# A change to a kernel

A Trainium2 kernel in Tile for eight cores. Each change is traced through the code before it is run; then its result is given, and at the end why.

## The inputs

From the reference program:

~~~python
kernel_name = 'mk_macaron_d1_jaxref_r8_7b21a2'
_drawn_inputs = setup_float32
def setup_float32(seed: int=0):
    np.random.seed(seed)
    _w = jnp.asarray
    def _L0_attn_setup():
        import jax, jax.numpy as jnp
        import numpy as np
        HIDDEN = 256
        N_HEADS = 16
        N_KV_HEADS = 4
        HEAD_DIM = 128
        THETA = 10000.0
        MASK_NEG = -2.3819763e+38
        def apply_rotary_emb(x, theta=THETA):
            B, S, H, D = x.shape
            half = D // 2
            freqs = 1.0 / theta ** (jnp.arange(0, D, 2, dtype=jnp.float32) / D)
            ang = jnp.arange(S, dtype=jnp.float32)[:, None] * freqs[None, :]
            cos = jnp.cos(ang)[None, :, None, :]
            sin = jnp.sin(ang)[None, :, None, :]
            xf = x.astype(jnp.float32)
            x1, x2 = (xf[..., :half], xf[..., half:])
            real = x1 * cos - x2 * sin
            imag = x1 * sin + x2 * cos
            return jnp.concatenate([real, imag], axis=-1).astype(x.dtype)
        key = jax.random.key(0)
        k1, k2, k3 = jax.random.split(key, 3)
        B, S = (2, 256)
        lim_qkv = 1.0 / np.sqrt(HIDDEN)
        lim_o = 1.0 / np.sqrt(N_HEADS * HEAD_DIM)
        x = jax.random.normal(k1, (B, S, HIDDEN), dtype=jnp.float32)
        Wqkv = jax.random.uniform(k2, (HIDDEN, (N_HEADS + 2 * N_KV_HEADS) * HEAD_DIM), minval=-lim_qkv, maxval=lim_qkv, dtype=jnp.float32)
        Wo = jax.random.uniform(k3, (N_HEADS * HEAD_DIM, HIDDEN), minval=-lim_o, maxval=lim_o, dtype=jnp.float32)
        return {'x': x, 'Wqkv': Wqkv, 'Wo': Wo}
    _L0_attn_in = _L0_attn_setup()
    def _L0_ffn_setup():
        import jax, jax.numpy as jnp
        import numpy as np
        B, T, D, F, E, K = (2, 128, 256, 96, 16, 2)
        key = jax.random.key(0)
        k0, k1, k2, k3, k4 = jax.random.split(key, 5)
        scale = 0.02
        return {'x': jax.random.normal(k0, (B, T, D), dtype=jnp.float32), 'router_w': jax.random.normal(k1, (D, E), dtype=jnp.float32) * scale, 'gate_w': jax.random.normal(k2, (E, D, F), dtype=jnp.float32) * scale, 'up_w': jax.random.normal(k3, (E, D, F), dtype=jnp.float32) * scale, 'down_w': jax.random.normal(k4, (E, F, D), dtype=jnp.float32) * scale}
    _L0_ffn_in = _L0_ffn_setup()
    _d = {'L0_attn_x': _L0_attn_in['x'], 'L0_attn_Wqkv': _L0_attn_in['Wqkv'], 'L0_attn_Wo': _L0_attn_in['Wo'], 'L0_ffn_router_w': _L0_ffn_in['router_w'], 'L0_ffn_gate_w': _L0_ffn_in['gate_w'], 'L0_ffn_up_w': _L0_ffn_in['up_w'], 'L0_ffn_down_w': _L0_ffn_in['down_w']}
    _x0 = _d['L0_attn_x']
    _d['L0_attn_x'] = jax.random.normal(jax.random.fold_in(jax.random.key(0), 1), (4, 512, 256), dtype=_x0.dtype)
    del _x0
    return _d
def setup_float32(seed=0):
    import zlib
    import numpy as np
    out = dict(_drawn_inputs(seed))
    spreads = {}
    factors = {'L0_ffn_router_w': 8.0,
     'L0_ffn_gate_w': 7.789,
     'L0_ffn_up_w': 7.719,
     'L0_ffn_down_w': 7.69}
    for name, (base, spread) in spreads.items():
        noise = np.random.default_rng([zlib.crc32(name.encode()), seed]).standard_normal(out[name].shape)
        drawn = base * np.exp(spread * noise) if base else spread * noise
        out[name] = jnp.asarray(drawn.astype(out[name].dtype))
    for name, factor in factors.items():
        out[name] = (out[name] * factor).astype(out[name].dtype)
    return out
def setup_inputs():
    return {k: jnp.asarray(v).astype(jnp.bfloat16) for k, v in setup_float32(0).items()}
~~~

## The kernel

This version passes the check below.

~~~python
import numpy as np
import ml_dtypes
from concourse import mybir, bass
from concourse.libnrt import PhysicalAddress
import concourse.replica_groups as rg
dt = mybir.dt
A = mybir.ActivationFunctionType
OP = mybir.AluOpType
F32, F16, BF = dt.float32, dt.float16, dt.bfloat16
PSUM = bass.MemoryType.PSUM
ENG = mybir.EngineType
def input_shard_spec():
    return {"L0_attn_x": (("core_a", "core_b"), None, None)}
def _tables():
    half = 64
    fr = 1.0 / 10000.0 ** (np.arange(0, 128, 2, dtype=np.float64) / 128)
    cs = np.zeros((2, 128, 2, 256), np.float32)
    bias = np.zeros((2, 128, 2), np.float32)
    for h in range(2):
        pos = np.concatenate([h * 128 + np.arange(128), (3 - h) * 128 + np.arange(128)])
        ang = (pos[None, :].astype(np.float32) * fr[:, None].astype(np.float32)).astype(np.float64)
        c, s = np.cos(ang), np.sin(ang)
        cs[h, :half, 0] = c
        cs[h, half:, 0] = c
        cs[h, :half, 1] = -s
        cs[h, half:, 1] = s
        bias[h, :, 0] = 0.0 if h == 1 else -1e30
        bias[h, :, 1] = 0.0 if h == 0 else -1e30
    sel = np.zeros((16, 4, 128), np.float32)
    for j in range(4):
        for p in range(128):
            e = 4 * j + p // 32
            sel[e, j, p] = 0.25
    perm = np.zeros((128, 128), np.float32)
    for d in range(128):
        perm[(d + 64) % 128, d] = 1.0
    return (cs.astype(ml_dtypes.bfloat16), bias, sel.astype(np.float16), np.eye(128, dtype=np.float16),
            perm.astype(ml_dtypes.bfloat16))
def kernel(tc, ins, outs):
    nc = tc.nc
    x = ins["L0_attn_x"]
    wqkv_d, wo_d = ins["L0_attn_Wqkv"], ins["L0_attn_Wo"]
    rw_d, gw_d, uw_d, dw_d = (ins["L0_ffn_" + n] for n in ("router_w", "gate_w", "up_w", "down_w"))
    out = outs[0]
    cs_n, bias_n, sel_n, id_n, perm_n = _tables()
    cs_d = nc.inline_tensor(cs_n, name="rope_cs")
    bias_d = nc.inline_tensor(bias_n, name="part_bias")
    sel_d = nc.inline_tensor(sel_n, name="sel_tab")
    perm_d = nc.inline_tensor(perm_n, name="perm_tab")
    id_d = nc.inline_tensor(id_n, name="ident_tab")
    from contextlib import ExitStack
    with ExitStack() as es:
        cst = es.enter_context(tc.tile_pool(name="cst", bufs=1))
        sm = es.enter_context(tc.tile_pool(name="sm", bufs=4))
        wk = es.enter_context(tc.tile_pool(name="wk", bufs=3))
        ps = es.enter_context(tc.tile_pool(name="ps", bufs=8, space=PSUM))
        gw = cst.tile([128, 2, 1536], BF, name="gw")
        uw = cst.tile([128, 2, 1536], BF, name="uw")
        def load_gu(eng, w, wd, j, k):
            eng.dma_start(out=w[:, k, j * 384:(j + 1) * 384].rearrange("d (e f) -> d e f", e=4),
                          in_=wd[4 * j:4 * j + 4, k * 128:(k + 1) * 128, :].rearrange("e d f -> d e f"))
        wz = cst.tile([128, 512], BF, name="wz")
        nc.vector.memset(wz[:], 0.0)
        hv = nc.vector.partition_id() % 2
        gat = [cst.tile([128, 8, 256], BF, name="gat%d" % t) for t in range(2)]
        for t in range(2):
            nc.vector.memset(gat[t][:], 0.0)
        xb4 = cst.tile([128, 4, 256], BF, name="xb4")
        xsrc = x[0].rearrange("(a p) d -> p a d", p=128)
        nc.sync.dma_start(out=xb4[:, 0:2], in_=xsrc[:, 0:2])
        nc.scalar.dma_start(out=xb4[:, 2:4], in_=xsrc[:, 2:4])
        ident = cst.tile([128, 128], F16, name="ident")
        nc.scalar.dma_start(out=ident[:], in_=id_d[:])
        load_gu(nc.sync, gw, gw_d, 0, 0)
        load_gu(nc.scalar, gw, gw_d, 0, 1)
        load_gu(nc.sync, uw, uw_d, 0, 0)
        load_gu(nc.sync, uw, uw_d, 0, 1)
        rw = cst.tile([128, 2, 16], BF, name="rw")
        nc.sync.dma_start(out=rw[:], in_=rw_d.rearrange("(k p) e -> p k e", p=128))
        for j in range(1, 4):
            for (w, wd) in ((gw, gw_d), (uw, uw_d)):
                for k in range(2):
                    load_gu(nc.sync, w, wd, j, k)
            if j == 1:
                sel = cst.tile([16, 4, 128], F16, name="sel")
                nc.sync.dma_start(out=sel[:], in_=sel_d[:])
        hh = nc.sync.partition_id() % 2
        dw = cst.tile([128, 12, 256], BF, name="dw")
        nc.sync.dma_start(out=dw[:].rearrange("p (j c) d -> p j c d", c=3),
                          in_=dw_d.rearrange("e f d -> (e f) d").rearrange("(j p c) d -> p j c d", j=4, c=3))
        wqkv = cst.tile([128, 2, 3072], BF, name="wqkv")
        wsrc = wqkv_d.rearrange("(k p) f -> p k f", p=128)
        nc.sync.dma_start(out=wqkv[:, :, 2048:3072], in_=wsrc[:, :, 2048:3072])
        nc.sync.dma_start(out=wqkv[:, :, 0:1024], in_=wsrc[:, :, 0:1024])
        perm = cst.tile([128, 128], BF, name="perm")
        nc.sync.dma_start(out=perm[:], in_=perm_d[:])
        cs = cst.tile([128, 2, 256], BF, name="cs")
        nc.sync.dma_start(out=cs[:], in_=cs_d[bass.ds(hh, 1)].rearrange("o p a t -> (o p) a t"))
        pb = cst.tile([128, 2], F32, name="pb")
        nc.sync.dma_start(out=pb[:], in_=bias_d[bass.ds(hh, 1)].rearrange("o p a -> (o p) a"))
        nc.sync.dma_start(out=wqkv[:, :, 1024:2048], in_=wsrc[:, :, 1024:2048])
        wo = cst.tile([128, 16, 256], BF, name="wo")
        nc.sync.dma_start(out=wo[:], in_=wo_d.rearrange("(h p) d -> p h d", p=128))
        nhalf = cst.tile([128, 1], F32, name="nhalf")
        nc.gpsimd.memset(nhalf[:], -0.5)
        dmy = cst.tile([128, 1], F32, name="dmy")
        nc.scalar.activation(dmy[:], nhalf[:, 0:1], A.Silu)
        kv = cst.tile([128, 2056], BF, name="kv")
        kvp = cst.tile([128, 2056], BF, name="kvp")
        kT = kv[:, 0:1024].rearrange("p (g t) -> p g t", g=4)
        vA = kv[:, 1024:2056].rearrange("p (t g d) -> p t g d", t=2, g=4)
        kTp = kvp[:, 0:1024].rearrange("p (g t) -> p g t", g=4)
        vAp = kvp[:, 1024:2056].rearrange("p (t g d) -> p t g d", t=2, g=4)
        for t in range(2):
            nc.gpsimd.memset(vA[:, t, :, 128:129], 1.0)
        def mm(shape=(128, 512), d=F32, name="mm"):
            return ps.tile(list(shape), d, name=name, tag="mm")
        def tsl(t):
            return slice(t * 128, (t + 1) * 128)
        xs = [xb4[:, bass.ds(hv, 1)].rearrange("p o d -> p (o d)"),
              xb4[:, bass.ds(3 - hv, 1)].rearrange("p o d -> p (o d)")]
        class Ln:
            def __init__(self, xin, add=None):
                self.x, self.add = xin, add
            def s0(self):
                nc.vector.tensor_tensor(self.x, self.add[0], self.add[1], op=OP.add)
            def s1(self):
                self.st = sm.tile([128, 6], F32, name="st")
                nc.vector.bn_stats(self.st[:], self.x)
            def s2(self):
                self.mv = sm.tile([128, 2], F32, name="mv")
                nc.vector.bn_aggr(self.mv[:], self.st[:])
            def s3(self):
                ve = sm.tile([128, 1], F32, name="ve")
                nc.vector.tensor_scalar(ve[:], self.mv[:, 1:2], 1e-5, None, OP.add)
                self.rs = sm.tile([128, 1], F32, name="rs")
                nc.gpsimd.tensor_tensor(self.rs[:], ve[:], nhalf[:], op=OP.pow)
            def s4(self):
                self.xm = wk.tile([128, 256], F32, name="xm")
                nc.vector.tensor_scalar(self.xm[:], self.x, self.mv[:, 0:1], None, OP.subtract)
            def a(self):
                if self.add:
                    self.s0()
                self.s1(); self.s2(); self.s3(); self.s4()
                return self
            def b(self):
                self.hi = wk.tile([128, 256], F16, name="hi")
                nc.vector.tensor_scalar(self.hi[:], self.xm[:], self.rs[:], None, OP.mult)
                return self
            def c(self):
                self.lo = wk.tile([128, 256], F16, name="lo")
                nc.vector.scalar_tensor_tensor(self.lo[:], self.xm[:], self.rs[:], self.hi[:], OP.mult, OP.subtract)
                return self
        def tpose(src, xT, t, cp):
            tp = mm(shape=(128, 2, 128), d=F16, name="tp")
            for k in range(2):
                nc.tensor.transpose(tp[:, k], src[:, k * 128:(k + 1) * 128], ident[:])
            cp(xT[:, :, tsl(t)], tp[:])
        class Moe:
            def __init__(self, nm):
                self.xT = cst.tile([128, 2, 256], F16, name="xT" + nm)
                self.lT = cst.tile([128, 2, 256], F16, name="lT" + nm)
                self.cT = cst.tile([16, 256], F16, name="cT" + nm)
                self.cb = [cst.tile([128, 4, 128], F16, name="cb%d%s" % (t, nm)) for t in range(2)]
                self.hs = {(t, j): cst.tile([128, 3, 128], F16, name="h%d%d%s" % (t, j, nm))
                           for t in range(2) for j in range(4)}
                self.ln, self.gu, self.su, self.ch = {}, {}, {}, {}
            def t_hi(self, t):
                tpose(self.ln[t].hi, self.xT, t, nc.vector.tensor_copy)
            def t_lo(self, t, cp):
                tpose(self.ln[t].lo, self.lT, t, cp)
            def router(self, tl):
                n = len(tl)
                lg = mm(shape=(128, n, 16), name="lg")
                for q, t in enumerate(tl):
                    i = 0
                    for src in (self.xT, self.lT):
                        for k in range(2):
                            nc.tensor.matmul(lg[:, q], src[:, k, tsl(t)], rw[:, k], start=i == 0, stop=i == 3)
                            i += 1
                m8 = sm.tile([128, n, 8], F32, name="m8_%d" % n)
                for q in range(n):
                    nc.vector.max(m8[:, q], lg[:, q])
                ss = sm.tile([128, n, 1], F32, name="ss%d" % n)
                nc.vector.tensor_tensor(ss[:], m8[:, :, 0:1], m8[:, :, 1:2], op=OP.add)
                z = sm.tile([128, n, 16], F32, name="z%d" % n)
                nc.vector.scalar_tensor_tensor(z[:], lg[:], 2.0, ss[:].broadcast_to([128, n, 16]), OP.mult, OP.subtract)
                th = sm.tile([128, n, 16], F32, name="th%d" % n)
                nc.scalar.activation(th[:], z[:], A.Tanh, scale=0.5)
                mk = sm.tile([128, n, 16], F32, name="mk%d" % n)
                nc.vector.tensor_tensor(mk[:], lg[:], m8[:, :, 1:2].broadcast_to([128, n, 16]), op=OP.is_ge)
                ch = sm.tile([128, n, 16], F16, name="ch%d" % n)
                nc.vector.scalar_tensor_tensor(ch[:], th[:], 1.0, mk[:], OP.add, OP.mult)
                for q, t in enumerate(tl):
                    self.ch[t] = ch[:, q]
            def ctr(self, tl):
                n = len(tl)
                ct = mm(shape=(16, n, 128), d=F16, name="ct")
                for q, t in enumerate(tl):
                    nc.tensor.transpose(ct[:, q], self.ch[t], ident[:])
                nc.vector.tensor_copy(self.cT[:, tl[0] * 128:(tl[-1] + 1) * 128], ct[:].rearrange("p t q -> p (t q)"))
            def cbm(self, t, cp):
                c = mm(shape=(128, 4, 128), name="cp")
                for j in range(4):
                    nc.tensor.matmul(c[:, j], sel[:, j], self.cT[:, tsl(t)], start=True, stop=True)
                cp(self.cb[t][:], c[:])
            def gum(self, t, j):
                gp, up = mm(shape=(128, 3, 128), name="gp"), mm(shape=(128, 3, 128), name="up")
                self.gu[t, j] = (gp, up)
                for (acc, w) in ((gp, gw), (up, uw)):
                    for c in range(3):
                        for k in range(2):
                            nc.tensor.matmul(acc[:, c], w[:, k, j * 384 + c:j * 384 + c + 382:3],
                                             self.xT[:, k, tsl(t)], start=k == 0, stop=k == 1)
            def act(self, t, j):
                gp, up = self.gu[t, j]
                s = wk.tile([128, 3, 128], F32, name="s")
                nc.scalar.activation(s[:], gp[:], A.Silu)
                su = wk.tile([128, 3, 128], F16, name="su", bufs=8)
                nc.vector.tensor_tensor(su[:], s[:], up[:], op=OP.mult)
                self.su[t, j] = su
            def hm(self, t, j, eng=None):
                (eng or nc.vector).tensor_tensor(self.hs[t, j][:], self.su[t, j][:],
                                                 self.cb[t][:, j:j + 1].broadcast_to([128, 3, 128]), op=OP.mult)
            def down(self, t, y, js):
                for j in js:
                    for c in range(3):
                        nc.tensor.matmul(y[:], self.hs[t, j][:, c], dw[:, 3 * j + c],
                                         start=(j == 0 and c == 0), stop=(j == 3 and c == 2))
        def ytile(t):
            return mm(shape=(128, 256), name="y%d" % t)
        es.enter_context(tc.manual_schedule(engines={ENG.PE, ENG.DVE, ENG.Activation}))
        vcopy, acopy = nc.vector.tensor_copy, nc.scalar.copy
        x1 = cst.tile([128, 2, 256], F32, name="x1")
        aT = cst.tile([128, 2, 256], F16, name="aT")
        m = Moe("a")
        for n in (512,) * 7 + (256,) * 3:
            wps = mm(name="warm")
            nc.tensor.matmul(wps[:, 0:n], wz[:, 0:128], wz[:, 0:n], start=True, stop=True)
        l0, l1 = m.ln[0], m.ln[1] = Ln(xs[0]), Ln(xs[1])
        l0.a(); l1.s1(); l1.s2(); l1.s3(); l0.b()
        m.t_hi(0)
        l1.s4(); l1.b()
        m.t_hi(1)
        l0.c(); l1.c()
        m.gum(0, 0); m.act(0, 0)
        for t in range(2):
            m.t_lo(t, acopy)
        m.router([0, 1])
        m.gum(1, 0); m.act(1, 0)
        m.gum(0, 1); m.act(0, 1)
        m.ctr([0, 1])
        m.gum(1, 1); m.act(1, 1)
        m.cbm(0, acopy); m.cbm(1, acopy)
        m.gum(0, 2); m.act(0, 2)
        for j in range(2):
            m.hm(0, j)
        m.gum(0, 3); m.act(0, 3)
        m.hm(0, 2)
        m.gum(1, 2); m.act(1, 2)
        m.hm(0, 3)
        m.gum(1, 3); m.act(1, 3)
        nc.scalar.activation(dmy[:], m.su[1, 3][:, 0, 0:1], A.Exp, scale=0.0)
        y = ytile(0)
        m.down(0, y, range(4))
        la = [Ln(x1[:, 0], (y[:], xs[0])), None]
        m.hm(1, 0); m.hm(1, 1)
        la[0].s0(); m.hm(1, 2); la[0].s1(); m.hm(1, 3); la[0].s2(); la[0].s3(); la[0].s4()
        y = ytile(1)
        m.down(1, y, range(4))
        la[1] = Ln(x1[:, 1], (y[:], xs[1]))
        la[0].b()
        la[1].s0(); la[1].s1()
        groups = [list(range(8))]
        def target(base, r):
            return PhysicalAddress.from_phys(rg.logical_to_physical_core_id(base + r))
        kraw = cst.tile([128, 4, 256], BF, name="kraw")
        raw = [cst.tile([128, 16, 128], BF, name="raw%d" % t) for t in range(2)]
        rot = [cst.tile([128, 16, 128], BF, name="rot%d" % t) for t in range(2)]
        qT = [cst.tile([128, 16, 128], BF, name="qT%d" % t) for t in range(2)]
        qc = {}
        def Kp(t):
            kp = mm(shape=(128, 4, 128), name="kp")
            for g in range(4):
                for k in range(2):
                    c0 = 2048 + g * 128
                    nc.tensor.matmul(kp[:, g], wqkv[:, k, c0:c0 + 128], aT[:, k, tsl(t)], start=k == 0, stop=k == 1)
            nc.scalar.copy(kraw[:, :, tsl(t)], kp[:])
        def Vp(t):
            vp = mm(shape=(128, 4, 128), name="vp")
            for k in range(2):
                nc.tensor.matmul(vp[:], aT[:, k, tsl(t)], wqkv[:, k, 2560:3072], start=k == 0, stop=k == 1)
            nc.scalar.copy(vA[:, t, :, 0:128], vp[:])
        rps = {}
        def Kr(t):
            rps[t] = mm(shape=(128, 4, 128), name="rp")
            nc.tensor.matmul(rps[t][:], perm[:], kraw[:, :, tsl(t)], start=True, stop=True)
        def Kf(t):
            kc = wk.tile([128, 4, 128], BF, name="kc")
            ks = wk.tile([128, 4, 128], BF, name="ks")
            nc.vector.tensor_tensor(kc[:], kraw[:, :, tsl(t)], cs[:, 0:1, tsl(t)].broadcast_to([128, 4, 128]), op=OP.mult)
            nc.vector.tensor_tensor(ks[:], rps[t][:], cs[:, 1:2, tsl(t)].broadcast_to([128, 4, 128]), op=OP.mult)
            nc.vector.tensor_tensor(kT[:, :, tsl(t)], kc[:], ks[:], op=OP.add)
        def Qp(t, g):
            qp = mm(shape=(128, 4, 128), name="qp")
            for a in range(4):
                for k in range(2):
                    c0 = g * 512 + a * 128
                    nc.tensor.matmul(qp[:, a], wqkv[:, k, c0:c0 + 128], aT[:, k, tsl(t)], start=k == 0, stop=k == 1)
            nc.scalar.copy(raw[t][:, 4 * g:4 * g + 4], qp[:])
            if g % 2 == 1:
                hs = slice(8 * (g // 2), 8 * (g // 2) + 8)
                nc.sync.dma_start(out=rot[t][0:64, hs], in_=raw[t][64:128, hs])
                nc.sync.dma_start(out=rot[t][64:128, hs], in_=raw[t][0:64, hs])
        def Qc(t, f, eng=None):
            hs = slice(8 * f, 8 * f + 8)
            qc[t, f] = wk.tile([128, 8, 128], BF, name="qc", bufs=4)
            (eng or nc.vector).tensor_tensor(qc[t, f][:], raw[t][:, hs], cs[:, 0:1, tsl(t)].broadcast_to([128, 8, 128]), op=OP.mult)
        def Qf(t, f):
            hs = slice(8 * f, 8 * f + 8)
            qs = wk.tile([128, 8, 128], BF, name="qs")
            nc.vector.tensor_tensor(qs[:], rot[t][:, hs], cs[:, 1:2, tsl(t)].broadcast_to([128, 8, 128]), op=OP.mult)
            nc.vector.tensor_tensor(qT[t][:, hs], qc[t, f][:], qs[:], op=OP.add)
        tpose(la[0].hi, aT, 0, vcopy)
        Kp(0); Vp(0)
        la[1].s2(); la[1].s3(); la[1].s4(); la[1].b()
        Qp(0, 0)
        Kr(0)
        Qp(0, 1)
        Qc(0, 0, nc.gpsimd)
        Kf(0)
        Qp(0, 2)
        tpose(la[1].hi, aT, 1, vcopy)
        Qp(0, 3)
        Qc(0, 1, nc.gpsimd)
        Kp(1); Vp(1)
        Qp(1, 0)
        Kr(1)
        Qf(0, 0)
        Kf(1)
        Qp(1, 1)
        Qf(0, 1)
        Qp(1, 2); Qp(1, 3)
        Qc(1, 0); Qc(1, 1)
        atT = [cst.tile([128, 16, 128], BF, name="atT%d" % t) for t in range(2)]
        SC = 128.0 ** -0.5
        with tc.collective(replica_groups=groups, shared_outs=[kvp[:], gat[0][:], gat[1][:]], sems=3) as cc:
            for arm in tc.SwitchCoreId([ENG.Pool], n=128):
                me = arm.logical % 8
                d = target(arm.logical - me, me ^ 1)
                cc.remote_dma(out_ap=kvp[:], in_ap=kv[:], pid=d.pnc, routing_id=d.rid,
                              dma_engine_mask=rg.get_dma_mask_from_physical(arm.pa.phys, d.phys),
                              remote_sem=cc.sems[0])
            cc.wait_inc(cc.sems[0], 16, acquire=[kvp[:]])
            BL = [(kT, vA, 0, 0, True, None), (kT, vA, 0, 1, False, None), (kT, vA, 1, 1, True, None),
                  (kTp, vAp, 0, 0, False, 0), (kTp, vAp, 0, 1, False, None), (kTp, vAp, 1, 1, False, 1)]
            pts, ans = {}, {}
            def S(g, n):
                kk, vv, bi, t, diag, bcol = BL[n]
                sp = mm(shape=(128, 4, 128), name="sp")
                nc.tensor.matmul(sp[:], kk[:, g, tsl(bi)], qT[t][:, 4 * g:4 * g + 4], start=True, stop=True)
                pt = wk.tile([128, 4, 128], BF, name="pt", bufs=16)
                if bcol is None:
                    nc.scalar.activation(pt[:], sp[:], A.Exp, scale=SC)
                else:
                    nc.scalar.activation(pt[:], sp[:], A.Exp, scale=SC, bias=pb[:, bcol:bcol + 1])
                if diag:
                    nc.gpsimd.affine_select(out=pt[:], in_=pt[:], pattern=[[0, 4], [1, 128]],
                                            compare_op=OP.is_ge, fill=0.0, base=0, channel_multiplier=-1)
                pts[g, n] = pt
            def AV(g, t, jp):
                if jp == 0:
                    ans[g, t] = wk.tile([128, 4, 128], F16, name="an", bufs=5)
                an = ans[g, t]
                ns = [n for n in range(6) if BL[n][3] == t]
                op = mm(shape=(128, 2, 129), name="op")
                for j in range(2):
                    for i, n in enumerate(ns):
                        nc.tensor.matmul(op[:, j], pts[g, n][:, 2 * jp + j], BL[n][1][:, BL[n][2], g],
                                         start=i == 0, stop=i == len(ns) - 1)
                rl = sm.tile([128, 2, 1], F32, name="rl")
                nc.vector.reciprocal(rl[:], op[:, :, 128:129])
                nc.vector.tensor_tensor(an[:, 2 * jp:2 * jp + 2], op[:, :, 0:128],
                                        rl[:].broadcast_to([128, 2, 128]), op=OP.mult)
            def T(g, t):
                tp = mm(shape=(128, 4, 128), d=F16, name="tp2")
                for j in range(4):
                    nc.tensor.transpose(tp[:, j], ans[g, t][:, j], ident[:])
                nc.vector.tensor_copy(atT[t][:, 4 * g:4 * g + 4], tp[:])
            yo = {}
            def O(t, hs):
                if t not in yo:
                    yo[t] = ytile(t)
                for h in hs:
                    nc.tensor.matmul(yo[t][:], atT[t][:, h], wo[:, h], start=h == 0, stop=h == 15)
            x2 = cst.tile([128, 2, 256], F32, name="x2")
            m = Moe("b")
            def AVf(g, t):
                AV(g, t, 0)
                AV(g, t, 1)
            for g in range(4):
                S(g, 0)
            S(0, 3); S(1, 3)
            AVf(0, 0)
            Qf(1, 0)
            S(2, 3)
            AVf(1, 0)
            S(3, 3)
            S(0, 1)
            AVf(2, 0)
            S(0, 2)
            AVf(3, 0)
            Qf(1, 1)
            T(0, 0)
            S(0, 4)
            T(1, 0)
            S(0, 5)
            T(2, 0)
            S(1, 1)
            T(3, 0)
            S(1, 2)
            O(0, range(0, 6))
            AV(0, 1, 0)
            S(1, 4)
            O(0, range(6, 12))
            S(1, 5)
            AV(0, 1, 1)
            O(0, range(12, 16))
            m.ln[0] = Ln(x2[:, 0], (yo[0][:], x1[:, 0])).a()
            S(2, 1)
            AV(1, 1, 0)
            m.ln[0].b()
            S(2, 2)
            T(0, 1)
            AV(1, 1, 1)
            S(2, 4)
            m.t_hi(0)
            m.ln[0].c()
            S(2, 5)
            m.t_lo(0, vcopy)
            T(1, 1)
            S(3, 1)
            m.router([0])
            AV(2, 1, 0)
            S(3, 2)
            O(1, range(0, 4))
            S(3, 4)
            m.ctr([0])
            AV(2, 1, 1)
            S(3, 5)
            O(1, range(4, 8))
            m.cbm(0, vcopy)
            T(2, 1)
            nc.scalar.activation(dmy[:], pts[3, 5][:, 0, 0:1], A.Silu, scale=0.0)
            AV(3, 1, 0)
            AV(3, 1, 1)
            m.gum(0, 0)
            T(3, 1)
            m.act(0, 0)
            O(1, range(8, 12))
            m.gum(0, 1)
            O(1, range(12, 16))
            l1 = m.ln[1] = Ln(x2[:, 1], (yo[1][:], x1[:, 1]))
            m.act(0, 1)
            l1.s0()
            m.hm(0, 0)
            l1.s1()
            m.hm(0, 1)
            l1.s2(); l1.s3(); l1.s4()
            m.gum(0, 2); m.act(0, 2)
            l1.b()
            m.gum(0, 3)
            m.t_hi(1)
            m.act(0, 3)
            l1.c()
            y = ytile(0)
            m.hm(0, 2)
            m.down(0, y, [0, 1])
            m.gum(1, 0)
            m.t_lo(1, acopy)
            m.act(1, 0)
            m.hm(0, 3)
            m.router([1])
            m.gum(1, 1); m.act(1, 1)
            m.down(0, y, [2])
            m.ctr([1])
            m.gum(1, 2); m.act(1, 2)
            m.cbm(1, acopy)
            m.gum(1, 3); m.act(1, 3)
            m.down(0, y, [3])
            def fin2(t, y):
                nc.vector.tensor_tensor(gat[t][:, t], y[:], x2[:, t], op=OP.add)
                for arm in tc.SwitchCoreId([ENG.Pool], n=128):
                    me = arm.logical % 8
                    base = arm.logical - me
                    if me == 0:
                        tot = 0
                        for r in range(1, 8):
                            mk = rg.get_dma_mask_from_physical(target(base, r).phys, arm.pa.phys)
                            tot += bin(mk).count("1")
                        cc.wait_inc(cc.sems[1 + t], tot, acquire=[gat[t][:]])
                    else:
                        d = target(base, 0)
                        mk = rg.get_dma_mask_from_physical(arm.pa.phys, d.phys)
                        b, h = me // 2, me % 2
                        cc.remote_dma(out_ap=gat[t][:, 2 * b + (h if t == 0 else 1 - h)], in_ap=gat[t][:, t],
                                      pid=d.pnc, routing_id=d.rid, dma_engine_mask=mk, remote_sem=cc.sems[1 + t])
                for i in range(2):
                    eng = nc.sync if i == 0 else nc.scalar
                    eng.dma_start(out=out.rearrange("b (k p) d -> p k b d", p=128)[:, 2 * t + i],
                                  in_=gat[t][:, i::2])
            for j in range(4):
                m.hm(1, j)
            fin2(0, y)
            y = ytile(1)
            m.down(1, y, range(4))
            fin2(1, y)
~~~

## The check

Each version is built for the chip and then run in the instruction-level simulator with its race detector on. The run must end, and the outputs must be finite and agree with the reference within bounds. A version can fail by a data race, a semaphore race, a deadlock, NaN or inf, wrong values, a read of memory that it has not written, or a refusal by the build. The simulator fills memory that was never written with NaN and refuses most reads of bytes that still belong to an earlier tile. Tile gives a tile its slot at its first write; tiles of one tag take their slots in the order in which the code first writes them, while other ready work may be reordered; a deadlock over slots is found when the kernel is built. The race detector takes semaphore waits and drains, with what follows from them, as order. Queue order serves between TensorE's matmuls and transposes, except in the row-tile case below; on another engine it does not order a compute instruction's write after an earlier compute instruction's read, whatever the distance. It also counts as data races, when nothing orders them, two engines on one PSUM bank and 32-partition quadrant, reads included; two matmuls from different row tiles of one tiling mode into one bank and quadrant; and two Pool instructions in which different Q7 cores both read or both write the same 16 partitions, the cores being counted from each operand's start partition. A wait on an engine's compute instruction covers its earlier compute instructions. Most reads of SBUF or PSUM bytes last written under another tensor's name are refused, padding included.

## Change 1, to the kernel above

~~~diff
--- before.py
+++ after.py
@@ -53,7 +53,7 @@
         cst = es.enter_context(tc.tile_pool(name="cst", bufs=1))
         sm = es.enter_context(tc.tile_pool(name="sm", bufs=4))
         wk = es.enter_context(tc.tile_pool(name="wk", bufs=3))
-        ps = es.enter_context(tc.tile_pool(name="ps", bufs=8, space=PSUM))
+        ps = es.enter_context(tc.tile_pool(name="ps", bufs=3, space=PSUM))
         gw = cst.tile([128, 2, 1536], BF, name="gw")
         uw = cst.tile([128, 2, 1536], BF, name="uw")
         def load_gu(eng, w, wd, j, k):
@@ -105,16 +105,17 @@
         nc.gpsimd.memset(nhalf[:], -0.5)
         dmy = cst.tile([128, 1], F32, name="dmy")
         nc.scalar.activation(dmy[:], nhalf[:, 0:1], A.Silu)
-        kv = cst.tile([128, 2056], BF, name="kv")
-        kvp = cst.tile([128, 2056], BF, name="kvp")
-        kT = kv[:, 0:1024].rearrange("p (g t) -> p g t", g=4)
-        vA = kv[:, 1024:2056].rearrange("p (t g d) -> p t g d", t=2, g=4)
-        kTp = kvp[:, 0:1024].rearrange("p (g t) -> p g t", g=4)
-        vAp = kvp[:, 1024:2056].rearrange("p (t g d) -> p t g d", t=2, g=4)
+        kv = [cst.tile([128, 1028], BF, name="kv%d" % t) for t in range(2)]
+        kvp = [cst.tile([128, 1028], BF, name="kvp%d" % t) for t in range(2)]
+        kT, vA, kTp, vAp = ([q[t][:, a:b].rearrange("p (g d) -> p g d", g=4) for t in range(2)]
+                            for (q, a, b) in ((kv, 0, 512), (kv, 512, 1028), (kvp, 0, 512), (kvp, 512, 1028)))
         for t in range(2):
-            nc.gpsimd.memset(vA[:, t, :, 128:129], 1.0)
-        def mm(shape=(128, 512), d=F32, name="mm"):
-            return ps.tile(list(shape), d, name=name, tag="mm")
+            nc.gpsimd.memset(vA[t][:, :, 128:129], 1.0)
+        def pa(shape=(128, 512), d=F32, name="pa"):
+            return ps.tile(list(shape), d, name=name, tag="pa")
+        def pv(shape=(128, 512), d=F32, name="pv"):
+            return ps.tile(list(shape), d, name=name, tag="pv")
+        vcopy, acopy = nc.vector.tensor_copy, nc.scalar.copy
         def tsl(t):
             return slice(t * 128, (t + 1) * 128)
         xs = [xb4[:, bass.ds(hv, 1)].rearrange("p o d -> p (o d)"),
@@ -152,7 +153,7 @@
                 nc.vector.scalar_tensor_tensor(self.lo[:], self.xm[:], self.rs[:], self.hi[:], OP.mult, OP.subtract)
                 return self
         def tpose(src, xT, t, cp):
-            tp = mm(shape=(128, 2, 128), d=F16, name="tp")
+            tp = (pv if cp is vcopy else pa)(shape=(128, 2, 128), d=F16, name="tp")
             for k in range(2):
                 nc.tensor.transpose(tp[:, k], src[:, k * 128:(k + 1) * 128], ident[:])
             cp(xT[:, :, tsl(t)], tp[:])
@@ -166,12 +167,12 @@
                            for t in range(2) for j in range(4)}
                 self.ln, self.gu, self.su, self.ch = {}, {}, {}, {}
             def t_hi(self, t):
-                tpose(self.ln[t].hi, self.xT, t, nc.vector.tensor_copy)
+                tpose(self.ln[t].hi, self.xT, t, vcopy)
             def t_lo(self, t, cp):
                 tpose(self.ln[t].lo, self.lT, t, cp)
             def router(self, tl):
                 n = len(tl)
-                lg = mm(shape=(128, n, 16), name="lg")
+                lg = pv(shape=(128, n, 16), name="lg")
                 for q, t in enumerate(tl):
                     i = 0
                     for src in (self.xT, self.lT):
@@ -195,17 +196,17 @@
                     self.ch[t] = ch[:, q]
             def ctr(self, tl):
                 n = len(tl)
-                ct = mm(shape=(16, n, 128), d=F16, name="ct")
+                ct = pv(shape=(16, n, 128), d=F16, name="ct")
                 for q, t in enumerate(tl):
                     nc.tensor.transpose(ct[:, q], self.ch[t], ident[:])
                 nc.vector.tensor_copy(self.cT[:, tl[0] * 128:(tl[-1] + 1) * 128], ct[:].rearrange("p t q -> p (t q)"))
             def cbm(self, t, cp):
-                c = mm(shape=(128, 4, 128), name="cp")
+                c = (pv if cp is vcopy else pa)(shape=(128, 4, 128), name="cp")
                 for j in range(4):
                     nc.tensor.matmul(c[:, j], sel[:, j], self.cT[:, tsl(t)], start=True, stop=True)
                 cp(self.cb[t][:], c[:])
             def gum(self, t, j):
-                gp, up = mm(shape=(128, 3, 128), name="gp"), mm(shape=(128, 3, 128), name="up")
+                gp, up = pa(shape=(128, 3, 128), name="gp"), pv(shape=(128, 3, 128), name="up")
                 self.gu[t, j] = (gp, up)
                 for (acc, w) in ((gp, gw), (up, uw)):
                     for c in range(3):
@@ -228,43 +229,47 @@
                         nc.tensor.matmul(y[:], self.hs[t, j][:, c], dw[:, 3 * j + c],
                                          start=(j == 0 and c == 0), stop=(j == 3 and c == 2))
         def ytile(t):
-            return mm(shape=(128, 256), name="y%d" % t)
+            return ps.tile([128, 256], F32, name="y%d" % t, tag="py", bufs=2)
         es.enter_context(tc.manual_schedule(engines={ENG.PE, ENG.DVE, ENG.Activation}))
-        vcopy, acopy = nc.vector.tensor_copy, nc.scalar.copy
         x1 = cst.tile([128, 2, 256], F32, name="x1")
         aT = cst.tile([128, 2, 256], F16, name="aT")
         m = Moe("a")
-        for n in (512,) * 7 + (256,) * 3:
-            wps = mm(name="warm")
-            nc.tensor.matmul(wps[:, 0:n], wz[:, 0:128], wz[:, 0:n], start=True, stop=True)
+        def warm(*ns):
+            for n in ns:
+                wps = ps.tile([128, 512], F32, name="warm", tag="py", bufs=2)
+                nc.tensor.matmul(wps[:, 0:n], wz[:, 0:128], wz[:, 0:n], start=True, stop=True)
+        warm(*((512,) * 8 + (256,) * 2))
         l0, l1 = m.ln[0], m.ln[1] = Ln(xs[0]), Ln(xs[1])
-        l0.a(); l1.s1(); l1.s2(); l1.s3(); l0.b()
+        l0.a(); l1.s1(); l1.s2(); l1.s3(); l1.s4(); l0.b()
         m.t_hi(0)
-        l1.s4(); l1.b()
+        warm(512)
+        l1.b()
         m.t_hi(1)
         l0.c(); l1.c()
+        warm(512)
         m.gum(0, 0); m.act(0, 0)
         for t in range(2):
             m.t_lo(t, acopy)
+        m.gum(1, 0)
         m.router([0, 1])
-        m.gum(1, 0); m.act(1, 0)
+        m.act(1, 0)
         m.gum(0, 1); m.act(0, 1)
         m.ctr([0, 1])
         m.gum(1, 1); m.act(1, 1)
         m.cbm(0, acopy); m.cbm(1, acopy)
         m.gum(0, 2); m.act(0, 2)
-        for j in range(2):
-            m.hm(0, j)
+        m.hm(0, 0, nc.gpsimd); m.hm(0, 1, nc.gpsimd); m.hm(1, 0, nc.gpsimd)
         m.gum(0, 3); m.act(0, 3)
         m.hm(0, 2)
-        m.gum(1, 2); m.act(1, 2)
+        m.gum(1, 2)
         m.hm(0, 3)
-        m.gum(1, 3); m.act(1, 3)
-        nc.scalar.activation(dmy[:], m.su[1, 3][:, 0, 0:1], A.Exp, scale=0.0)
+        m.act(1, 2)
+        m.hm(1, 1, nc.gpsimd)
         y = ytile(0)
         m.down(0, y, range(4))
         la = [Ln(x1[:, 0], (y[:], xs[0])), None]
-        m.hm(1, 0); m.hm(1, 1)
+        m.gum(1, 3); m.act(1, 3)
+        nc.scalar.activation(dmy[:], m.su[1, 3][:, 0, 0:1], A.Exp, scale=0.0)
         la[0].s0(); m.hm(1, 2); la[0].s1(); m.hm(1, 3); la[0].s2(); la[0].s3(); la[0].s4()
         y = ytile(1)
         m.down(1, y, range(4))
@@ -280,29 +285,29 @@
         qT = [cst.tile([128, 16, 128], BF, name="qT%d" % t) for t in range(2)]
         qc = {}
         def Kp(t):
-            kp = mm(shape=(128, 4, 128), name="kp")
+            kp = pa(shape=(128, 4, 128), name="kp")
             for g in range(4):
                 for k in range(2):
                     c0 = 2048 + g * 128
                     nc.tensor.matmul(kp[:, g], wqkv[:, k, c0:c0 + 128], aT[:, k, tsl(t)], start=k == 0, stop=k == 1)
             nc.scalar.copy(kraw[:, :, tsl(t)], kp[:])
         def Vp(t):
-            vp = mm(shape=(128, 4, 128), name="vp")
+            vp = pa(shape=(128, 4, 128), name="vp")
             for k in range(2):
                 nc.tensor.matmul(vp[:], aT[:, k, tsl(t)], wqkv[:, k, 2560:3072], start=k == 0, stop=k == 1)
-            nc.scalar.copy(vA[:, t, :, 0:128], vp[:])
+            nc.scalar.copy(vA[t][:, :, 0:128], vp[:])
         rps = {}
         def Kr(t):
-            rps[t] = mm(shape=(128, 4, 128), name="rp")
+            rps[t] = pv(shape=(128, 4, 128), name="rp")
             nc.tensor.matmul(rps[t][:], perm[:], kraw[:, :, tsl(t)], start=True, stop=True)
         def Kf(t):
             kc = wk.tile([128, 4, 128], BF, name="kc")
             ks = wk.tile([128, 4, 128], BF, name="ks")
             nc.vector.tensor_tensor(kc[:], kraw[:, :, tsl(t)], cs[:, 0:1, tsl(t)].broadcast_to([128, 4, 128]), op=OP.mult)
             nc.vector.tensor_tensor(ks[:], rps[t][:], cs[:, 1:2, tsl(t)].broadcast_to([128, 4, 128]), op=OP.mult)
-            nc.vector.tensor_tensor(kT[:, :, tsl(t)], kc[:], ks[:], op=OP.add)
+            nc.vector.tensor_tensor(kT[t], kc[:], ks[:], op=OP.add)
         def Qp(t, g):
-            qp = mm(shape=(128, 4, 128), name="qp")
+            qp = pa(shape=(128, 4, 128), name="qp")
             for a in range(4):
                 for k in range(2):
                     c0 = g * 512 + a * 128
@@ -321,44 +326,49 @@
             qs = wk.tile([128, 8, 128], BF, name="qs")
             nc.vector.tensor_tensor(qs[:], rot[t][:, hs], cs[:, 1:2, tsl(t)].broadcast_to([128, 8, 128]), op=OP.mult)
             nc.vector.tensor_tensor(qT[t][:, hs], qc[t, f][:], qs[:], op=OP.add)
-        tpose(la[0].hi, aT, 0, vcopy)
-        Kp(0); Vp(0)
-        la[1].s2(); la[1].s3(); la[1].s4(); la[1].b()
-        Qp(0, 0)
-        Kr(0)
-        Qp(0, 1)
-        Qc(0, 0, nc.gpsimd)
-        Kf(0)
-        Qp(0, 2)
-        tpose(la[1].hi, aT, 1, vcopy)
-        Qp(0, 3)
-        Qc(0, 1, nc.gpsimd)
-        Kp(1); Vp(1)
-        Qp(1, 0)
-        Kr(1)
-        Qf(0, 0)
-        Kf(1)
-        Qp(1, 1)
-        Qf(0, 1)
-        Qp(1, 2); Qp(1, 3)
-        Qc(1, 0); Qc(1, 1)
         atT = [cst.tile([128, 16, 128], BF, name="atT%d" % t) for t in range(2)]
         SC = 128.0 ** -0.5
-        with tc.collective(replica_groups=groups, shared_outs=[kvp[:], gat[0][:], gat[1][:]], sems=3) as cc:
-            for arm in tc.SwitchCoreId([ENG.Pool], n=128):
-                me = arm.logical % 8
-                d = target(arm.logical - me, me ^ 1)
-                cc.remote_dma(out_ap=kvp[:], in_ap=kv[:], pid=d.pnc, routing_id=d.rid,
-                              dma_engine_mask=rg.get_dma_mask_from_physical(arm.pa.phys, d.phys),
-                              remote_sem=cc.sems[0])
-            cc.wait_inc(cc.sems[0], 16, acquire=[kvp[:]])
+        with tc.collective(replica_groups=groups, shared_outs=[kvp[0][:], kvp[1][:], gat[0][:], gat[1][:]], sems=4) as cc:
+            def send(t):
+                for arm in tc.SwitchCoreId([ENG.Pool], n=128):
+                    me = arm.logical % 8
+                    d = target(arm.logical - me, me ^ 1)
+                    cc.remote_dma(out_ap=kvp[t][:], in_ap=kv[t][:], pid=d.pnc, routing_id=d.rid,
+                                  dma_engine_mask=rg.get_dma_mask_from_physical(arm.pa.phys, d.phys),
+                                  remote_sem=cc.sems[2 + t])
+            tpose(la[0].hi, aT, 0, vcopy)
+            Qp(0, 0); Qp(0, 1)
+            la[1].s2(); la[1].s3(); la[1].s4(); la[1].b()
+            Qc(0, 0, nc.gpsimd)
+            Kp(0); Vp(0)
+            Qp(0, 2)
+            Kr(0)
+            Kf(0)
+            send(0)
+            tpose(la[1].hi, aT, 1, vcopy)
+            Qp(0, 3)
+            Qc(0, 1, nc.gpsimd)
+            Kp(1); Vp(1)
+            Qp(1, 0)
+            Kr(1)
+            Qf(0, 0)
+            Kf(1)
+            Qp(1, 1)
+            Qc(1, 0)
+            send(1)
+            Qp(1, 2)
+            Qf(0, 1)
+            Qp(1, 3)
+            Qc(1, 1)
+            for t in range(2):
+                cc.wait_inc(cc.sems[2 + t], 16, acquire=[kvp[t][:]])
             BL = [(kT, vA, 0, 0, True, None), (kT, vA, 0, 1, False, None), (kT, vA, 1, 1, True, None),
                   (kTp, vAp, 0, 0, False, 0), (kTp, vAp, 0, 1, False, None), (kTp, vAp, 1, 1, False, 1)]
             pts, ans = {}, {}
             def S(g, n):
                 kk, vv, bi, t, diag, bcol = BL[n]
-                sp = mm(shape=(128, 4, 128), name="sp")
-                nc.tensor.matmul(sp[:], kk[:, g, tsl(bi)], qT[t][:, 4 * g:4 * g + 4], start=True, stop=True)
+                sp = pa(shape=(128, 4, 128), name="sp")
+                nc.tensor.matmul(sp[:], kk[bi][:, g], qT[t][:, 4 * g:4 * g + 4], start=True, stop=True)
                 pt = wk.tile([128, 4, 128], BF, name="pt", bufs=16)
                 if bcol is None:
                     nc.scalar.activation(pt[:], sp[:], A.Exp, scale=SC)
@@ -373,17 +383,17 @@
                     ans[g, t] = wk.tile([128, 4, 128], F16, name="an", bufs=5)
                 an = ans[g, t]
                 ns = [n for n in range(6) if BL[n][3] == t]
-                op = mm(shape=(128, 2, 129), name="op")
+                op = pv(shape=(128, 2, 129), name="op")
                 for j in range(2):
                     for i, n in enumerate(ns):
-                        nc.tensor.matmul(op[:, j], pts[g, n][:, 2 * jp + j], BL[n][1][:, BL[n][2], g],
+                        nc.tensor.matmul(op[:, j], pts[g, n][:, 2 * jp + j], BL[n][1][BL[n][2]][:, g],
                                          start=i == 0, stop=i == len(ns) - 1)
                 rl = sm.tile([128, 2, 1], F32, name="rl")
                 nc.vector.reciprocal(rl[:], op[:, :, 128:129])
                 nc.vector.tensor_tensor(an[:, 2 * jp:2 * jp + 2], op[:, :, 0:128],
                                         rl[:].broadcast_to([128, 2, 128]), op=OP.mult)
             def T(g, t):
-                tp = mm(shape=(128, 4, 128), d=F16, name="tp2")
+                tp = pv(shape=(128, 4, 128), d=F16, name="tp2")
                 for j in range(4):
                     nc.tensor.transpose(tp[:, j], ans[g, t][:, j], ident[:])
                 nc.vector.tensor_copy(atT[t][:, 4 * g:4 * g + 4], tp[:])
@@ -398,18 +408,18 @@
             def AVf(g, t):
                 AV(g, t, 0)
                 AV(g, t, 1)
-            for g in range(4):
-                S(g, 0)
+            S(0, 0); S(1, 0)
             S(0, 3); S(1, 3)
+            S(2, 0); S(3, 0)
             AVf(0, 0)
-            Qf(1, 0)
             S(2, 3)
             AVf(1, 0)
+            Qf(1, 0)
             S(3, 3)
+            AVf(2, 0)
             S(0, 1)
-            AVf(2, 0)
+            AVf(3, 0)
             S(0, 2)
-            AVf(3, 0)
             Qf(1, 1)
             T(0, 0)
             S(0, 4)
~~~

### Trace

1. Hunks in order.
- `ps` goes from bufs=8 to bufs=3, with three tags later.
- `kv`/`kvp` become two tiles each of [128, 1028] BF; `kT, vA, kTp, vAp` become lists per t; the ones memset follows.
- `mm` becomes `pa` and `pv`; `vcopy, acopy` move up.
- `tpose`, `router`, `ctr`, `cbm`, `gum` choose a tag.
- `ytile` and the warm matmuls use tag "py", bufs=2.
- The first Moe block is reordered, with three `hm` on gpsimd.
- Kp, Vp, Kr, Kf, Qp change tags and indices.
- The Q/K/V sequence moves inside `tc.collective`, which has sems=4; `send(t)` raises `cc.sems[2 + t]`, with two `wait_inc`.
- S, AV, T change tags and indices; the head of the attention order changes.
- `fin2` is in no hunk.

2. PSUM space. Tags are pa 3, pv 3, py 2, each slot one bank: 8 banks of 8. The largest tile is [128, 4, 128] F32 = 2048 bytes, exactly one bank; `op` is 2·129·4 = 1032 bytes. It fits.

3. kv layout. Columns 0:512 are 4·128 for K, and 512:1028 is 516 = 4·129 for V with the ones column. `q[t][:, a:b].rearrange("p (g d) -> p g d", g=4)` gives d=128 and d=129. `kk[bi][:, g]` is [128, 128] and `BL[n][1][BL[n][2]][:, g]` is [128, 129], as before. Column 128 comes from `nc.gpsimd.memset(vA[t][:, :, 128:129], 1.0)`, columns 0:128 from Vp, K from Kf. Every byte of `kv[t]` is written before `send(t)` reads it: Kp(0), Vp(0), Kr(0), Kf(0) precede send(0), and Kp(1), Vp(1), Kr(1), Kf(1) precede send(1). Nothing here goes unwritten.

4. Does `cp is vcopy` choose the intended tag? The callers pass the stored name `vcopy` itself, and `t_hi` was altered to do so. A bound method kept in one variable is identical to itself, so the test holds.

5. Can the pa or pv slots deadlock in the first Moe? PE, DVE and ACT run as written, so a fourth tile of a tag is safe if it finds all readers of the first already written.
- pv: tp(0), tp(1), up(0,0), up(1,0), lg, up(0,1), ct, up(1,1). up(1,0) reuses tp(0), already copied. lg reuses tp(1). up(0,1) reuses up(0,0), read by act(0,0). ct reuses lg, read inside `m.router([0, 1])`; up(1,0) is read by `m.act(1, 0)` just before gum(0,1).
- pa: gp(0,0), lo(0), lo(1), gp(1,0): the fourth reuses gp(0,0), read by act(0,0).
- Later, gum(1,2) comes before `m.hm(0, 3)` and act(1,2), with no other tile between.
No reader comes after its successor's first write.

6. py: the warm tiles have no reader and one writing engine. y0 is read by la[0].s0, y1 by la[1].s0. yo[0] then takes y0's slot and yo[1] takes y1's. The second-phase y0 is first written at `m.down(0, y, [0, 1])`, after yo[0] was read in `.a()`. The last y1 follows l1.s0, which read yo[1]. Clear.

7. Attention slots. pt order is (0,0) (1,0) (0,3) (1,3) (2,0) (3,0) (2,3) (3,3) (0,1) (0,2) (0,4) (0,5) (1,1) (1,2) (1,4) (1,5), which fills 16. The 17th, (2,1), reuses (0,0), consumed by AVf(0,0); the 24th, (3,5), reuses (3,3), consumed by AVf(3,0). The sixth `an`, (1,1), reuses (0,0), transposed by T(0,0). In the second Moe, up(0,0), tp2 of T(3,1), act(0,0), up(0,1) never keep more than three pv tiles open. S(0,1) needs `qT[1]` heads 0:4 from Qf(1,0), now two calls earlier. No cycle is found.

8. Pool. The three `hm` on gpsimd read `su` and `cb` and write `hs`, all in SBUF. The Trainium skill's PSUM page bars GpSimd from PSUM, and no operand is there. All start at partition 0, so each Q7 core stays on its own 16 partitions. `m.down(1, ...)` comes after hm(1,0) to hm(1,3). Qc(0,0) comes after Qp(0,0) and Qp(0,1); Qc(0,1) after Qp(0,3). Legal.

9. Semaphores, listed by index. Passing code: kv exchange on sems[0], fin2(0) on sems[1], fin2(1) on sems[2], three distinct. New code: send(0) on `cc.sems[2 + t]` = sems[2]; send(1) on sems[3]. fin2 still has `remote_sem=cc.sems[1 + t]` and `cc.wait_inc(cc.sems[1 + t], tot, ...)`: t=0 gives sems[1], t=1 gives sems[2]. sems[0] is idle, and sems[2] has two uses.

10. Is the double use harmless because one comes long after the other? On core 0, sems[2] receives increments from core 1's send(0), and from cores 1 to 7 in fin2(1), where each non-zero core does `cc.remote_dma(out_ap=gat[t][:, ...], ..., remote_sem=cc.sems[1 + t])` to `target(base, 0)`. Core 0's first wait is `cc.wait_inc(cc.sems[2 + t], 16, acquire=[kvp[t][:]])` with t=0. For safety, every fin2(1) send would have to follow that wait.

11. What orders core 3's fin2(1) after core 0's wait? Core 3 exchanges kv only with core 2, since `me ^ 1` of 3 is 2. Its fin2 sends carry its own results, and the only core whose arm in fin2 has a `cc.wait_inc` is core 0. No printed line makes cores 2 to 7 wait for core 0 or 1 between entering the collective and fin2(1). If the pair 0/1 lags, core 3's increments on core 0's sems[2] can satisfy the 16 while core 1's kv has not landed. Core 0 would then read `kvp[0]` too early. That one wait can be met by different increments, which the race detector counts whatever the simulated timing is. The DMA page's warning about two DMAs in flight sharing one semaphore describes this hazard. A cumulative count in wait_inc would mend the final total, but not the first wait.

12. Other cores: on cores 1 to 7 the only send that raises sems[2] is the partner's send(0), and sems[3] has a single use everywhere. The fault sits on core 0 alone, and core 0 is among the eight that are run.

13. Weighing. Slots, spaces, shapes and first writes close. The sems[2] collision exists on every schedule as a missing order, and stale values would appear only under unlucky timing. How wait_inc is implemented is not printed; a build refusal or a hang from the mixed count is a lesser possibility. The forecast is a semaphore race on core 0's wait for `kvp[0]`.

Verdict before the run: it fails with a semaphore race (chance of passing: 6 in 100).

### Result

The version failed with a semaphore race.

~~~text
concourse.bass_interp.WorkerRaceCondition: Worker process crashed during simulation: 1 (exit code 1)
Worker 1 raised bass_rust.SemaphoreRace: core 1 (I-1709) increments semaphore 103:collective_2_88 from 16 to 32 and is ordered neither after PE (I-4509)'s wait for it >= 16 nor after core 1 (I-572) (incremented it to 16), which that wait counted: on hardware it may land first and be what that wait saw instead.
~~~

## Trying a fix

Steps 9 and 10 found it. I-572 fits core 1's send(0) and I-1709 its fin2(1) send, both likely raising core 0's sems[2]. PE's wait for 16 guards `kvp[0]`. Moving fin2 to sems[0] and sems[1] gives each of the four transfers its own slot and leaves the split exchange intact.

~~~diff
--- before.py
+++ after.py
@@ -509,5 +509,5 @@
                             mk = rg.get_dma_mask_from_physical(target(base, r).phys, arm.pa.phys)
                             tot += bin(mk).count("1")
-                        cc.wait_inc(cc.sems[1 + t], tot, acquire=[gat[t][:]])
+                        cc.wait_inc(cc.sems[t], tot, acquire=[gat[t][:]])
                     else:
                         d = target(base, 0)
@@ -515,5 +515,5 @@
                         b, h = me // 2, me % 2
                         cc.remote_dma(out_ap=gat[t][:, 2 * b + (h if t == 0 else 1 - h)], in_ap=gat[t][:, t],
-                                      pid=d.pnc, routing_id=d.rid, dma_engine_mask=mk, remote_sem=cc.sems[1 + t])
+                                      pid=d.pnc, routing_id=d.rid, dma_engine_mask=mk, remote_sem=cc.sems[t])
                 for i in range(2):
                     eng = nc.sync if i == 0 else nc.scalar
~~~

The two exchanges keep sems[2] and sems[3], and the two gathers take sems[0] and sems[1], all within `sems=4`. Increments and announced totals move together, so no count changes. No other increment then reaches the slot behind the wait for `kvp[0]`. The build already accepted the slots and shapes. The remaining risk is a fault that the stopped run had not reached, such as a race on Pool or in the final gather; that seems unlikely. Chance of passing: 92 in 100.

The patched version passed the check.

The pass confirms that moving `fin2` to slots 0 and 1 closes the shared slot, though the patched version was not run on a chip. The code settles which sends the two instruction numbers belong to: core 1 sends only to core 0, and of its four sends only `send(0)` and that of `fin2(1)` raised the same slot there. The patch cures the fault: every announced count moves with its increments, no order is added, and the split exchange stays. No other place needs mending.

## Why change 1 failed

The message gives the rule for another core's increment and a `>=` wait: the increment must be ordered after a wait that did not count it, or after the increments that the wait counted. Before the change `fin2` kept to it, as the exchange had slot 0 to itself. The DMA page likewise asks for one semaphore per in-flight slot. No early landing was shown: nothing printed has the pair landing in the wrong order, and the check fails the version for the missing order itself.

The trace in hindsight. Steps 9 to 11 decided it: the list of slots, then the missing order into core 0's wait on `cc.sems[2]`. Step 11 argues through core 3; the message names core 1 for both increments, a sender that step 10 had already included.

Steps 1 and 8 are false: "three `hm` on gpsimd". There are four: (0, 0), (0, 1), (1, 0) and (1, 1). Step 7 is false: "now two calls earlier". `Qf(1, 0)` is three calls before `S(0, 1)`, with `S(3, 3)` and `AVf(2, 0)` between; the order still holds.

Step 10 is false where it calls the `cc.wait_inc` line core 0's first wait: that line only declares the count, and the readers of `kvp[0]` wait. Its last sentence is too strict: a `fin2(1)` send ordered after the increments of `send(0)` that the wait counted would be safe too. Steps 11 and 13 left the working of wait_inc open; the message shows a PE instruction carrying the wait. The race shows that the build did not refuse; that run stopped there, so a hang from the mixed count was not tested. The patched version's pass supports the slot steps 5 to 7.

To carry over. When an exchange inside a collective is split and its semaphores renumbered, list every index expression evaluated for each t, unchanged helpers included, and check that no receiver's slot takes a send that its wait does not count and that is ordered neither after that wait nor after the increments it counted.
